# A change to a kernel

A Trainium2 kernel in Tile. Each change is traced through the code before it is run; then its result is given, and at the end why.

## The kernel

This version passes the check below. Parts that the changes do not touch are left out, as marked.

~~~python
from contextlib import ExitStack
import concourse.bass as bass
import concourse.tile as tile
from concourse import mybir
from concourse.bass import ds
from concourse._compat import with_exitstack
F32 = mybir.dt.float32
BF16 = mybir.dt.bfloat16
I32 = mybir.dt.int32
AF = mybir.ActivationFunctionType
OP = mybir.AluOpType
AX = mybir.AxisListType
ET = mybir.EngineType
P = 128
D = 128
H = 4
C = D // H
HW = C + 1
AW = H * HW
RW = AW + H
VW = RW + 1
T = 14
CE = P * T
S = T + 2
G = 4
LN_EPS = 1e-5
FAR = float(1 << 20)
LOW = -3e37
@with_exitstack
def gnn_kernel(ctx: ExitStack, tc: tile.TileContext, a: dict, out: bass.AP):
    nc = tc.nc
    N = out.shape[0]
    E = a["edge_attr_128"].shape[0]
    NCH = a["dst_rows"].shape[0]
    NB = -(-N // P)
    groups = [(c, min(G, NCH - c)) for c in range(0, NCH - G, G)]
    last = groups[-1][0] + groups[-1][1]
    groups += [(c, 1) for c in range(last, NCH)]
    group_of = {c: (g, c - g[0]) for g in groups for c in range(g[0], g[0] + g[1])}
    const = ctx.enter_context(tc.tile_pool(name="const", bufs=1))
    dram = ctx.enter_context(tc.tile_pool(name="dram", bufs=1, space=bass.MemoryType.DRAM))
    flag = const.tile([1, 1], I32, name="flag")
    n0i = const.tile([1, NCH + 1], I32, name="n0i")
    nc.sync.dma_start(n0i, a["n0_row"])
    srcs = const.tile([P, NCH, T], I32, name="srcs")
    rel = const.tile([P, NCH, T], F32, name="rel")
    same = const.tile([P, NCH, S], F32, name="same")
    lastf = const.tile([P, NCH, T], BF16, name="lastf")
    thru = const.tile([P, NCH, 2], F32, name="thru")
    nid = const.tile([P, NCH], F32, name="nid")
    khot = const.tile([P, NCH], F32, name="khot")
    pcol = const.tile([P, 1], F32, name="pcol")
    nc.sync.dma_start(pcol, a["c_col"])
    ones = const.tile([P, 1], F32, name="ones")
    nc.vector.memset(ones, 1.0)
    ident = const.tile([P, P], F32, name="ident")
    nc.sync.dma_start(ident, a["c_ident"])
    wlr = const.tile([P, 2, D], F32, name="wlr")
    nc.sync.dma_start(wlr[:, 0, :], a["L0_gnn_W_l"])
    nc.sync.dma_start(wlr[:, 1, :], a["L0_gnn_W_r"])
    xl_d = dram.tile([NB * P, D], F32, name="xl_d")
    x1_d = dram.tile([NB * P + P, D], F32, name="x1_d")
    with tc.tile_pool(name="pw", bufs=1) as pw, tc.tile_pool(name="pv", bufs=2) as pv, \
            tc.tile_pool(name="pp", bufs=2, space=bass.MemoryType.PSUM) as pp:
        dsth = pw.tile([P, NCH, S], I32, name="dsth")
        nc.scalar.dma_start(dsth, a["dst_halo"].rearrange("p (c s) -> p c s", s=S))
        n0b = pw.tile([P, 2, NCH + 1], I32, name="n0b")
        nc.scalar.dma_start(n0b[:, 0, :], a["n0_row"].to_broadcast([P, NCH + 1]))
        nc.scalar.dma_start(n0b[:, 1, :NCH], a["dl_row"].to_broadcast([P, NCH]))
        nc.scalar.dma_start(srcs, a["src_lay"].rearrange("p (c t) -> p c t", t=T))
        n0f = pw.tile([P, NCH + 1], F32, name="n0f")
        nc.vector.tensor_copy(n0f, n0b[:, 0, :])
        dlf = pw.tile([P, NCH], F32, name="dlf")
        nc.vector.tensor_copy(dlf, n0b[:, 1, :NCH])
        bad = pw.tile([P, 4], F32, name="bad")
        kd = pw.tile([P, NCH], F32, name="kd")
        nc.vector.tensor_sub(kd, n0f[:, 1:], n0f[:, :NCH])
        nc.vector.tensor_scalar(khot, kd, pcol, None, op0=OP.is_equal)
        nc.vector.tensor_scalar(nid, n0f[:, :NCH], pcol, None, op0=OP.add)
        odd = pw.tile([P, 3, NCH], F32, name="odd")
        nc.vector.tensor_scalar(odd[:, 0, :], kd, 1.0, None, op0=OP.is_lt)
        nc.vector.tensor_scalar(odd[:, 1, :], kd, float(P - 1), None, op0=OP.is_gt)
        nc.vector.tensor_tensor(odd[:, 2, :NCH - 1], dlf[:, :NCH - 1], n0f[:, 1:NCH], op=OP.is_gt)
        nc.vector.tensor_scalar(odd[:, 2, NCH - 1:], n0f[:, NCH - 2:NCH - 1], float(N - P), None,
                                op0=OP.is_gt)
        nc.vector.tensor_reduce(bad[:, 0:1], odd.rearrange("p k c -> p (k c)"), axis=AX.X, op=OP.max)
        dstf = pw.tile([P, NCH, S], F32, name="dstf")
        nc.vector.tensor_copy(dstf, dsth)
        down = pw.tile([P, NCH, S - 1], F32, name="down")
        nc.vector.tensor_tensor(down, dstf[:, :, :S - 1], dstf[:, :, 1:], op=OP.is_gt)
        nc.vector.tensor_reduce(bad[:, 1:2], down.rearrange("p c s -> p (c s)"), axis=AX.X, op=OP.max)
        nc.vector.tensor_max(bad[:, 2:3], bad[:, 0:1], bad[:, 1:2])
        pb = pp.tile([1, 1], F32, name="pb", bufs=1)
        nc.tensor.matmul(pb, bad[:, 2:3], ones, start=True, stop=True)
        nc.vector.tensor_scalar(flag, pb, 0.0, None, op0=OP.is_equal)
        nc.vector.memset(same[:, :, 0:1], 0.0)
        nc.vector.tensor_tensor(same[:, :, 1:], dstf[:, :, :S - 1], dstf[:, :, 1:], op=OP.is_equal)
        nc.vector.tensor_scalar(lastf, same[:, :, 2:], -1.0, 1.0, op0=OP.mult, op1=OP.add)
        nc.vector.tensor_sub(rel, dstf[:, :, 1:T + 1],
                             n0f[:, :NCH, None].to_broadcast([P, NCH, T]))
        nc.vector.tensor_tensor(thru[:, :, 0], dstf[:, :, 0], dstf[:, :, T], op=OP.is_equal)
        nc.vector.tensor_tensor(thru[:, :, 1], dstf[:, :, 1], dstf[:, :, T + 1], op=OP.is_equal)
        nc.vector.tensor_scalar(thru, thru, -1.0, -LOW, op0=OP.add, op1=OP.mult)
        XG = 7
        x_of = a["x_pad"][:NB * P, :].rearrange("(p g) d -> p g d", g=NB)
        xl_of = xl_d[:, :].rearrange("(p g) d -> p g d", g=NB)
        for b0 in range(0, NB, XG):
            n = min(XG, NB - b0)
            xt = pv.tile([P, XG, D], F32, name="xt", bufs=3)
            nc.sync.dma_start(xt[:, :n], x_of[:, b0:b0 + n, :])
            xs = pv.tile([P, XG, D], F32, name="xs", bufs=3)
            for j0 in range(0, n, 4):
                m = min(4, n - j0)
                pT = pp.tile([P, 4, P], F32, name="pT")
                for j in range(m):
                    nc.tensor.transpose(pT[:, j, :], xt[:, j0 + j, :], ident)
                xT = pv.tile([P, 4, P], F32, name="xT")
                nc.scalar.copy(xT[:, :m], pT[:, :m])
                pl = pp.tile([P, 4, D], F32, name="pl")
                for j in range(m):
                    nc.tensor.matmul(pl[:, j, :], xT[:, j, :], wlr[:, 0, :], start=True, stop=True)
                nc.vector.tensor_copy(xs[:, j0:j0 + m], pl[:, :m])
            nc.sync.dma_start(xl_of[:, b0:b0 + n, :], xs[:, :n])
    fits = nc.values_load(flag[0:1, 0:1], min_val=0, max_val=1)
    with tc.If(fits > 0) as cond:
        fast_path(tc, a, out, locals())
    with cond.Else():
        general_path(tc, a, out)
@with_exitstack
def fast_path(ctx: ExitStack, tc: tile.TileContext, a: dict, out: bass.AP, g: dict):
    nc = tc.nc
    N, E, NCH, groups, group_of = (g[k] for k in ("N", "E", "NCH", "groups", "group_of"))
    n0i, srcs, rel, same, lastf, thru, nid, khot, pcol, ident, wlr, xl_d, x1_d = (g[k] for k in (
        "n0i", "srcs", "rel", "same", "lastf", "thru", "nid", "khot", "pcol", "ident", "wlr",
        "xl_d", "x1_d"))
    ctx.enter_context(tc.manual_schedule())
    cp = ctx.enter_context(tc.tile_pool(name="fc", bufs=1))
    iota = cp.tile([P, 1, P], F32, name="iota")
    nc.sync.dma_start(iota[:, 0, :], a["c_iota"][:, :P].to_broadcast([P, P]))
    rows = {}
    for name in ("L0_gnn_bias", "L0_gnn_ln_gamma", "L0_gnn_ln_beta", "L1_gnn_b2"):
        rows[name] = cp.tile([P, 1, D], F32, name=name)
        nc.sync.dma_start(rows[name][:, 0, :], a[name].to_broadcast([P, D]))
    w12 = cp.tile([P, 2, D], F32, name="w12")
    nc.sync.dma_start(w12[:, 0, :], a["L1_gnn_W1"])
    nc.sync.dma_start(w12[:, 1, :], a["L1_gnn_W2"])
    b1 = cp.tile([P, 1], F32, name="b1")
    nc.sync.dma_start(b1, a["L1_gnn_b1"])
    att = cp.tile([P, 1], F32, name="att")
    nc.sync.dma_start(att, a["L0_gnn_att"])
    heads = cp.tile([P, H], F32, name="heads")
    nc.sync.dma_start(heads, a["c_heads"])
    attm = cp.tile([P, H], F32, name="attm")
    nc.vector.tensor_scalar(attm, heads, att, None, op0=OP.mult)
    eps = cp.tile([P, 1], F32, name="eps")
    nc.vector.memset(eps, LN_EPS)
    eps2 = cp.tile([P, 1], F32, name="eps2")
    x1w = cp.tile([P, NCH, D], F32, name="x1w")
    def first_node(c, most=N):
        return nc.values_load(n0i[0:1, c:c + 1], engines=[ET.SP], min_val=0, max_val=most)
    def gather(pool, table, c):
        got = pool.tile([P, T, D], F32, name="got", bufs=4)
        for t in range(T):
            nc.gpsimd.indirect_dma_start(
                out=got[:, t, :], out_offset=None, in_=table[:N, :],
                in_offset=bass.IndirectOffsetOnAxis(ap=srcs[:, c, t:t + 1], axis=0))
        return got
    nrel = cp.tile([P, NCH, T], BF16, name="nrel")
    nc.vector.tensor_scalar(nrel, rel, -1.0, -FAR, op0=OP.mult, op1=OP.max)
    def edge_by_node(od, c, t0, m):
        for t in range(t0, t0 + m):
            nc.scalar.activation(od[:, t, :], iota[:, 0, :], AF.Abs, bias=nrel[:, c, t:t + 1])
        nc.scalar.activation(od[:, t0:t0 + m, :], od[:, t0:t0 + m, :], AF.Relu, bias=1.0, scale=-1.0)
    def layernorm(w, of, n):
        st = w.tile([P, G, 6], F32, name="st")
        mv = w.tile([P, G, 2], F32, name="mv")
        for j in range(n):
            nc.vector.bn_stats(st[:, j, :], of[:, j, :])
            nc.vector.bn_aggr(mv[:, j, :], st[:, j, :])
        sd = w.tile([P, G], F32, name="sd")
        nc.scalar.activation(sd[:, :n], mv[:, :n, 1], AF.Sqrt, bias=eps)
        nc.vector.reciprocal(sd[:, :n], sd[:, :n])
        for j in range(n):
            nc.vector.tensor_scalar(of[:, j, :], of[:, j, :], mv[:, j, 0:1], sd[:, j:j + 1],
                                    op0=OP.subtract, op1=OP.mult)
    with tc.tile_pool(name="ew", bufs=2) as ew, \
            tc.tile_pool(name="ep", bufs=1, space=bass.MemoryType.PSUM) as ep:
        quads = [(t, min(4, T - t)) for t in range(0, T, 4)]
        pairs = [(c, min(2, NCH - c)) for c in range(0, NCH, 2)]
        keep = []
        for i in range(2):
            mask = ew.tile([P, H * S + 1], F32, name=f"mask{i}", bufs=1)
            nc.vector.memset(mask[:, H * S:], LOW)
            rf = ew.tile([H, P + 1], F32, name=f"rf{i}", bufs=1)
            nc.vector.memset(rf[:, 0:1], LOW)
            rb = ew.tile([H, P + 1], F32, name=f"rb{i}", bufs=1)
            nc.vector.memset(rb[:, P:], LOW)
            keep.append((mask, rf, rb))
        live = {}
        def put(name, c, tile_):
            live[name, c] = tile_
            return tile_
        def load0(c):
            row = put("row", c, ew.tile([P, CE], I32, name="row"))
            for t0, m in quads:
                nc.sync.dma_start(row[:, t0 * P:(t0 + m) * P],
                                  a["dst_rows"][c:c + 1, t0 * P:(t0 + m) * P].to_broadcast([P, m * P]))
            if c % 2 == 0:
                put("x", c, ew.tile([P, 2, D], F32, name="xg", bufs=5))
            nc.sync.dma_start(live["x", c - c % 2][:, c % 2, :], a["x_pad"][ds(first_node(c), P), :])
        def nodes1(c):
            pn = put("pn", c, ep.tile([P, 4, P], F32, name="pn"))
            nc.tensor.transpose(pn[:, 0, :], live["x", c - c % 2][:, c % 2, :], ident)
            xT = put("xT", c, ew.tile([P, P], F32, name="xT"))
            nc.scalar.copy(xT, pn[:, 0, :])
        def nodes2(c):
            pn, xT = live.pop(("pn", c)), live.pop(("xT", c))
            nc.tensor.matmul(pn[:, 1, :], wlr[:, 0, :], xT, start=True, stop=False)
            nc.tensor.matmul(pn[:, 1, :], wlr[:, 1, :], xT, start=False, stop=True)
            nc.tensor.matmul(pn[:, 2:4, :], xT, wlr, start=True, stop=True)
            lks = put("lks", c, ew.tile([P, P], F32, name="lks"))
            nc.scalar.mul(lks, pn[:, 1, :], 0.2)
            nc.vector.tensor_max(lks, pn[:, 1, :], lks)
            sr = put("sr", c, ew.tile([P, RW + H], F32, name="sr", bufs=4))
            hd = sr[:, :AW].rearrange("p (h c) -> p h c", h=H)
            nc.vector.memset(hd[:, :, C:], 1.0)
            parts = put("parts", c, ew.tile([P, 3, D], BF16, name="parts"))
            nc.scalar.copy(parts[:, 0, :], pn[:, 3, :])
            nc.scalar.copy(hd[:, :, :C], pn[:, 2, :].rearrange("p (h c) -> p h c", h=H))
            put("pn", c, pn)
        def parts2(c):
            parts = live["parts", c]
            r1 = put("r1", c, ew.tile([P, D], F32, name="r1"))
            nc.vector.tensor_sub(r1, live.pop(("pn", c))[:, 3, :], parts[:, 0, :])
            nc.scalar.copy(parts[:, 1, :], r1)
        def parts3(c):
            parts = live["parts", c]
            nc.vector.tensor_sub(parts[:, 2, :], live.pop(("r1", c)), parts[:, 1, :])
        def nodes3(c):
            pm = ep.tile([P, 4 * P], F32, name="pm", bufs=2)
            nc.tensor.matmul(pm[:, :H], live.pop(("lks", c)), attm, start=True, stop=True)
            nc.vector.tensor_copy(live["sr", c][:, AW:RW], pm[:, :H])
        def node_by_edge(c, q):
            if q == 0:
                put("odt", c, ew.tile([P, CE], BF16, name="odt"))
            t0, m = quads[q]
            nc.vector.tensor_scalar(live["odt", c][:, t0 * P:(t0 + m) * P],
                                    live["row", c][:, t0 * P:(t0 + m) * P], nid[:, c:c + 1], None,
                                    op0=OP.is_equal)
        def products(c, q):
            t0, m = quads[q]
            ph = put("ph", (c, q), ep.tile([P, 4 * P], F32, name="ph", bufs=3))
            parts, odt, got = live["parts", c], live["odt", c], live["got", c]
            for k in range(3):
                nc.tensor.matmul(ph[:, :m * P], parts[:, k, :], odt[:, t0 * P:(t0 + m) * P],
                                 start=(k == 0), stop=False)
            for t in range(m):
                nc.tensor.matmul(ph[:, t * P:(t + 1) * P], got[:, t0 + t, :], ident,
                                 start=False, stop=(t == m - 1))
        def leaky(c, q):
            t0, m = quads[q]
            ph = live.pop(("ph", (c, q)))
            lk = put("lk", (c, q), ew.tile([P, 4 * P], F32, name="lk", bufs=3))
            nc.scalar.mul(lk[:, :m * P], ph[:, :m * P], 0.2)
            nc.vector.tensor_max(lk[:, :m * P], ph[:, :m * P], lk[:, :m * P])
        def away(c, t0, t1):
            if t0 == 0:
                put("od", c, ew.tile([P, T, P], F32, name="od"))
            for t in range(t0, t1):
                nc.scalar.activation(live["od", c][:, t, :], iota[:, 0, :], AF.Abs,
                                     bias=nrel[:, c, t:t + 1])
        def edge_by_node0(c):
            od = live["od", c]
            nc.scalar.activation(od, od, AF.Relu, bias=1.0, scale=-1.0)
        def scores(c, q):
            t0, m = quads[q]
            if q == 0:
                put("sc", c, ep.tile([P, H, T], F32, name="sc"))
            lk = live.pop(("lk", (c, q)))
            for t in range(m):
                nc.tensor.matmul(live["sc", c][:, :, t0 + t], lk[:, t * P:(t + 1) * P], attm,
                                 start=True, stop=True)
        def scan(o, m, d):
            nc.vector.tensor_tensor_scan(o, m, d, LOW, op0=OP.add, op1=OP.max)
        def weights1(c):
            mask, rf, rb = keep[c % 2]
            s = put("s", c, ew.tile([P, H * S], F32, name="s"))
            sv = s.rearrange("p (h s) -> p h s", h=H)
            nc.vector.memset(sv[:, :, 0:S:S - 1], LOW)
            nc.vector.tensor_scalar(mask[:, :H * S].rearrange("p (h s) -> p h s", h=H),
                                    same[:, c, None, :].to_broadcast([P, H, S]), -1.0, -LOW,
                                    op0=OP.add, op1=OP.mult)
            nc.scalar.copy(sv[:, :, 1:T + 1], live.pop(("sc", c)))
            fwd = put("fwd", c, ew.tile([P, H * S], F32, name="fwd"))
            bwd = put("bwd", c, ew.tile([P, H * S], F32, name="bwd"))
            scan(fwd, mask[:, :H * S], s)
            scan(bwd[:, ::-1], mask[:, :0:-1], s[:, ::-1])
        def weights2(c):
            fwd, bwd = live["fwd", c], live["bwd", c]
            pt = put("pt", c, ep.tile([P, 4 * P], F32, name="pm", bufs=2)[:H].rearrange(
                "h (k p) -> h k p", k=4))
            for i in range(2):
                nc.tensor.transpose(pt[:, 2 + i, :], thru[:, c, i:i + 1].to_broadcast([P, H]), ident)
            nc.tensor.transpose(pt[:, 0, :], fwd[:, T::S], ident)
            nc.tensor.transpose(pt[:, 1, :], bwd[:, 1::S], ident)
            rm = put("rm", c, ew.tile([H, 2, P], F32, name="rm"))
            nc.scalar.copy(rm, pt[:, 2:4, :])
        def weights3(c):
            mask, rf, rb = keep[c % 2]
            pt, rm = live.pop(("pt", c)), live.pop(("rm", c))
            scan(rf[:, 1:], rm[:, 0, :], pt[:, 0, :])
            scan(rb[:, P - 1::-1], rm[:, 1, ::-1], pt[:, 1, ::-1])
        def weights4(c):
            mask, rf, rb = keep[c % 2]
            pm = put("pm", c, ep.tile([P, 4 * P], F32, name="pm", bufs=2))
            nc.tensor.transpose(pm[:, :H], rf[:, :P], ident[:H, :H])
            nc.tensor.transpose(pm[:, H:2 * H], rb[:, 1:], ident[:H, :H])
        def weights5(c):
            mask, rf, rb = keep[c % 2]
            pm, s, fwd, bwd = (live.pop((k, c)) for k in ("pm", "s", "fwd", "bwd"))
            sv = s.rearrange("p (h s) -> p h s", h=H)
            nc.vector.tensor_copy(sv[:, :, 0:S:S - 1],
                                  pm[:, :2 * H].rearrange("p (k h) -> p h k", h=H))
            scan(fwd, mask[:, :H * S], s)
            scan(bwd[:, ::-1], mask[:, :0:-1], fwd[:, ::-1])
            mv = bwd.rearrange("p (h s) -> p h s", h=H)[:, :, 1:T + 1]
            arg = ew.tile([P, H, T], F32, name="arg")
            nc.vector.tensor_sub(arg, sv[:, :, 1:T + 1], mv)
            v = put("val", c, ew.tile([P, T, VW], F32, name="val"))
            vh = v[:, :, :AW].rearrange("p t (h c) -> p t h c", h=H)
            nc.scalar.activation(vh[:, :, :, C], arg.rearrange("p h t -> p t h"), AF.Exp)
            nc.scalar.copy(v[:, :, RW], lastf[:, c, :])
            nc.vector.tensor_mul(v[:, :, AW:RW], mv.rearrange("p h t -> p t h"),
                                 lastf[:, c, :, None].to_broadcast([P, T, H]))
        def messages(c, q):
            t0, m = quads[q]
            vh = live["val", c][:, t0:t0 + m, :AW].rearrange("p t (h c) -> p t h c", h=H)
            nc.vector.tensor_mul(vh[:, :, :, :C],
                                 live["got", c][:, t0:t0 + m, :].rearrange("p t (h c) -> p t h c", h=H),
                                 vh[:, :, :, C:].to_broadcast([P, m, H, C]))
        def sums(c):
            ps = put("ps", c, ep.tile([P, VW], F32, name="ps"))
            v, od = live.pop(("val", c)), live.pop(("od", c))
            for t in range(T):
                nc.tensor.matmul(ps, od[:, t, :], v[:, t, :], start=(t == 0), stop=(t == T - 1))
        def merge1(c):
            ps, sr = live["ps", c], live["sr", c]
            none = ew.tile([P, 1], F32, name="none")
            nc.vector.tensor_scalar(none, ps[:, RW:], -1.0, -LOW, op0=OP.add, op1=OP.mult)
            nc.vector.tensor_scalar(sr[:, RW:], ps[:, AW:RW], none, None, op0=OP.add)
            rec = put("rec", c, ew.tile([P, RW], F32, name="rec"))
            nc.vector.tensor_max(rec[:, AW:], sr[:, AW:RW], sr[:, RW:])
            fall = put("fall", c, ew.tile([P, 2, H], F32, name="fall"))
            nc.vector.tensor_sub(fall, sr[:, AW:].rearrange("p (k h) -> p k h", h=H),
                                 rec[:, None, AW:].to_broadcast([P, 2, H]))
            nc.scalar.activation(fall, fall, AF.Exp)
        def merge2(c):
            ps, sr, rec, fall = (live.pop((k, c)) for k in ("ps", "sr", "rec", "fall"))
            part = ew.tile([P, H, HW], F32, name="part")
            rv = rec[:, :AW].rearrange("p (h c) -> p h c", h=H)
            nc.vector.tensor_mul(part, ps[:, :AW].rearrange("p (h c) -> p h c", h=H),
                                 fall[:, 1, :, None].to_broadcast([P, H, HW]))
            nc.vector.tensor_mul(rv, sr[:, :AW].rearrange("p (h c) -> p h c", h=H),
                                 fall[:, 0, :, None].to_broadcast([P, H, HW]))
            nc.vector.tensor_add(rv, rv, part)
            rd = ew.tile([P, H], F32, name="rd")
# ... lines 367 to 370 left out
        def carry(c):
            if c + 1 < NCH:
                pc = put("pc", c, ep.tile([P, 4 * P], F32, name="pm", bufs=2))
                nc.tensor.matmul(pc[0:1, :RW], khot[:, c:c + 1], live.pop(("rec", c)), start=True,
                                 stop=True)
                nc.vector.tensor_copy(live["sr", c + 1][0:1, :RW], live.pop(("pc", c))[0:1, :RW])
        def stats(k, i):
            c0, n = pairs[k]
            st = ew.tile([P, 2, 6], F32, name="st")
            mv = live["mv", k + i]
            for j in range(n):
                nc.vector.bn_stats(st[:, j, :], x1w[:, c0 + j, :])
                nc.vector.bn_aggr(mv[:, 2 * i + j, :], st[:, j, :])
        def norm(k, i):
            c0, n = pairs[k]
            mv, sd = live["mv", k + i], live["sd", k + i]
            for j in range(n):
                o = x1w[:, c0 + j, :]
                nc.vector.tensor_scalar(o, o, mv[:, 2 * i + j, 0:1], sd[:, 2 * i + j:2 * i + j + 1],
                                        op0=OP.subtract, op1=OP.mult)
        def both(k, name):
            c0, n = pairs[k]
            xb = ew.tile([P, 2, D], F32, name="xb")
            nc.vector.tensor_add(xb[:, :n], live["x", c0][:, :n], rows[name].to_broadcast([P, n, D]))
            return x1w[:, c0:c0 + n, :], xb[:, :n], n
        def new_mv(k):
            mv = put("mv", k, ew.tile([P, 4, 2], F32, name="mv"))
            nc.vector.memset(mv, 1.0)
        def norm1a(k):
            if k == 0:
                new_mv(k)
            o, xb, n = both(k, "L0_gnn_bias")
            nc.vector.tensor_add(o, o, xb)
            stats(k, 0)
        def roots(k):
            sd = put("sd", k, ew.tile([P, 4], F32, name="sd"))
            nc.scalar.activation(sd, live["mv", k][:, :, 1], AF.Sqrt, bias=eps)
            nc.scalar.activation(eps2, eps, AF.Exp)
            nc.vector.reciprocal(sd, sd)
        def norm1b(k):
            new_mv(k + 1)
            norm(k, 0)
            o, xb, n = both(k, "L0_gnn_ln_beta")
            nc.vector.tensor_mul(o, o, rows["L0_gnn_ln_gamma"].to_broadcast([P, n, D]))
            nc.vector.tensor_add(o, o, xb)
            stats(k, 1)
        def norm2(k):
            norm(k, 1)
            c0, n = pairs[k]
            for c in range(c0, c0 + n):
                nc.sync.dma_start(x1_d[ds(first_node(c), P), :], x1w[:, c, :])
        load0(0)
        load0(1)
        put("got", 0, gather(ew, xl_d, 0))
        nodes1(0)
        nodes2(0)
# ... lines 427 to 431 left out
        for c in range(NCH + 2):
# ... lines 433 to 436 left out
            if nxt:
                put("got", c + 1, gather(ew, xl_d, c + 1))
            if on:
                products(c, 0)
# ... lines 441 to 513 left out
    with tc.tile_pool(name="gw", bufs=2) as gw, \
            tc.tile_pool(name="gp", bufs=1, space=bass.MemoryType.PSUM) as gp:
        eas, gots, hs, ods = {}, {}, {}, {}
        def load1(c):
            ea = gw.tile([P, T, D], F32, name="ea", bufs=3)
            left = E - c * CE
            if left >= CE:
                nc.sync.dma_start(ea, a["edge_attr_128"][c * CE:(c + 1) * CE, :].rearrange(
                    "(p t) d -> p t d", t=T))
            else:
                full, more = left // T, left % T
                nc.vector.memset(ea, 0.0)
# ... lines 526 to 531 left out
        def edges1(c):
            ods[c] = gw.tile([P, T, P], F32, name="od")
            for t in range(0, T, 7):
                edge_by_node(ods[c], c, t, 7)
        def sums1(c):
            ea, got, od = eas.pop(c), gots.pop(c), ods.pop(c)
            ps = gp.tile([P, D], F32, name="ps", bufs=2)
            for t in range(T):
                nc.tensor.matmul(ps, od[:, t, :], ea[:, t, :], start=(t == 0), stop=False)
                nc.tensor.matmul(ps, od[:, t, :], got[:, t, :], start=False, stop=(t == T - 1))
            grp, j = group_of[c]
            if j == 0:
                hs[grp] = gw.tile([P, G, D], F32, name="h")
# ... lines 545 to 548 left out
            if c + 1 < NCH:
                ns = gw.tile([P, D], F32, name="ns")
                nc.scalar.copy(ns, ps)
                pc = gp.tile([1, D], F32, name="pc", bufs=2)
# ... lines 553 to 556 left out
        def finish1(grp):
            c0, n = grp
            h, x1 = hs.pop(grp), x1w[:, c0:c0 + n, :]
            pT = gp.tile([P, G, P], F32, name="pT")
            for j in range(n):
                nc.tensor.transpose(pT[:, j, :], h[:, j, :], ident)
            hT = gw.tile([P, G, P], F32, name="hT")
            nc.scalar.copy(hT[:, :n], pT[:, :n])
            pu = gp.tile([P, G, P], F32, name="pu")
            nc.tensor.matmul(pu[:, :n], w12[:, 0, :], hT[:, :n], start=True, stop=True)
            z = gw.tile([P, G, P], F32, name="z")
# ... lines 568 to 570 left out
            po = gp.tile([P, G, D], F32, name="po")
# ... lines 572 to 574 left out
            y = gw.tile([P, G, D], F32, name="y")
            nc.vector.tensor_add(y[:, :n], po[:, :n], x1)
            layernorm(gw, y, n)
            for j in range(n):
# ... lines 579 to 581 left out
                else:
                    rows_i = gw.tile([P, 1], I32, name="rows_i", bufs=1)
                    nc.vector.tensor_copy(rows_i, nid[:, c:c + 1])
                    nc.gpsimd.indirect_dma_start(
                        out=out[:, :], out_offset=bass.IndirectOffsetOnAxis(ap=rows_i[:, 0:1], axis=0),
                        in_=y[:, j, :], in_offset=None, bounds_check=N - 1, oob_is_err=False)
        load1(0)
        load1(1)
# ... lines 590 to 599 left out
def general_path(ctx: ExitStack, tc: tile.TileContext, a: dict, out: bass.AP):
    nc = tc.nc
    T, U, LOW = 4, 16, -1e38
    CE, SW = P * T, AW + D
    N = out.shape[0]
    E = a["edge_attr_128"].shape[0]
    NB = -(-N // P)
    NCH = -(-E // CE)
    K = -(-NCH // P)
    assert E >= CE and NB <= P and K * P <= 512
    VMAX = NB * NCH
    VROWS = -(-(VMAX + U) // 512) * 512
    G = 7
    groups = [(b, min(G, NB - b)) for b in range(0, NB, G)]
    const = ctx.enter_context(tc.tile_pool(name="const", bufs=1))
    state = ctx.enter_context(tc.tile_pool(name="state", bufs=1))
    dram = ctx.enter_context(tc.tile_pool(name="dram", bufs=1, space=bass.MemoryType.DRAM))
    xl_d = dram.tile([NB * P, D], F32, name="xl_d")
    xr_d = dram.tile([(NB + 1) * P, D], F32, name="xr_d")
    x1_d = dram.tile([NB * P, D], F32, name="x1_d")
    tbl_d = dram.tile([1, VROWS * 4], I32, name="tbl_d")
    ident = const.tile([P, P], F32, name="ident")
    nc.sync.dma_start(ident, a["c_ident"])
    identb = const.tile([P, P], BF16, name="identb")
    nc.vector.tensor_copy(identb, ident)
    iota = const.tile([P, 512], F32, name="iota")
    nc.sync.dma_start(iota, a["c_iota"].to_broadcast([P, 512]))
    first = const.tile([P, NB + 1], F32, name="first")
    nc.sync.dma_start(first, a["c_first"].to_broadcast([P, NB + 1]))
    pcol = const.tile([P, 1], F32, name="pcol")
    nc.sync.dma_start(pcol, a["c_col"])
    nid = const.tile([P, NB + 1], F32, name="nid")
    nc.vector.tensor_scalar(nid, first, pcol, None, op0=OP.add)
    wl = const.tile([P, D], F32, name="wl")
    wr = const.tile([P, D], F32, name="wr")
    w1 = const.tile([P, D], F32, name="w1")
    w2 = const.tile([P, D], F32, name="w2")
# ... lines 637 to 639 left out
    for name in ("L0_gnn_bias", "L0_gnn_ln_gamma", "L0_gnn_ln_beta", "L1_gnn_b2"):
        rows[name] = const.tile([P, 1, D], F32, name=name)
        nc.sync.dma_start(rows[name][:, 0, :], a[name].to_broadcast([P, D]))
    b1 = const.tile([P, 1], F32, name="b1")
    nc.sync.dma_start(b1, a["L1_gnn_b1"])
    att = const.tile([P, 1], F32, name="att")
    nc.sync.dma_start(att, a["L0_gnn_att"])
    heads = const.tile([P, H], F32, name="heads")
    nc.sync.dma_start(heads, a["c_heads"])
    attm = const.tile([P, H], F32, name="attm")
    nc.vector.tensor_scalar(attm, heads, att, None, op0=OP.mult)
    attb = const.tile([P, H, P], F32, name="attb")
    for h in range(H):
        nc.vector.tensor_copy(attb[:, h, :], attm[:, h:h + 1].to_broadcast([P, P]))
    eps = const.tile([P, 1], F32, name="eps")
    nc.vector.memset(eps, LN_EPS)
    acc = state.tile([P, NB + 1, SW], F32, name="acc")
    mx = state.tile([P, NB + 1, H], F32, name="mx")
    vis = state.tile([1, 1], I32, name="vis")
# ... lines 659 to 661 left out
    def rows_of(t, b, n):
        return t[b * P:(b + n) * P, :].rearrange("(g p) d -> p g d", p=P)
    with tc.tile_pool(name="vw", bufs=1) as vw, \
            tc.tile_pool(name="vp", bufs=1, space=bass.MemoryType.PSUM) as vp:
        dd = vw.tile([P, K, CE], I32, name="dd")
        nc.vector.memset(dd[:, K - 1, :], -1)
        for k in range(K):
            n = min(P, NCH - k * P)
            nc.sync.dma_start(dd[:n, k, :], a["dst_pad"][:, k * P * CE:(k * P + n) * CE].rearrange(
                "o (c e) -> (o c) e", e=CE))
        ends = vw.tile([P, 2, K], F32, name="ends")
        nc.vector.tensor_reduce(ends[:, 1, :], dd, axis=AX.X, op=OP.max)
        none = vw.tile([P, K, CE], F32, name="none")
        nc.vector.tensor_scalar(none, dd, 0.0, FAR, op0=OP.is_lt, op1=OP.mult)
        nc.vector.tensor_add(none, none, dd)
        nc.vector.tensor_reduce(ends[:, 0, :], none, axis=AX.X, op=OP.min)
        spread = []
        for s in range(2):
            ps = vp.tile([P, K * P], F32, name=f"ends{s}")
# ... lines 681 to 685 left out
        lim = vw.tile([P, 2], F32, name="lim")
        nc.vector.tensor_scalar(lim[:, 1:2], pcol, float(P), None, op0=OP.mult)
        nc.vector.tensor_scalar(lim[:, 0:1], lim[:, 1:2], float(P - 1), None, op0=OP.add)
        ov = vw.tile([P, K * P], F32, name="ov")
        ov2 = vw.tile([P, K * P], F32, name="ov2")
# ... lines 691 to 693 left out
        blk = vw.tile([P, 5], F32, name="blk")
        lo, hi, cnt, end, beg = (blk[:NB, i:i + 1] for i in range(5))
        nc.vector.scalar_tensor_tensor(ov2[:NB], iota[:NB, :K * P], -FAR, ov[:NB],
                                       op0=OP.add, op1=OP.mult)
        nc.vector.tensor_reduce(lo, ov2[:NB], axis=AX.X, op=OP.min)
        nc.vector.tensor_scalar(lo, lo, FAR, None, op0=OP.add)
        nc.vector.scalar_tensor_tensor(ov2[:NB], iota[:NB, :K * P], 1.0, ov[:NB],
                                       op0=OP.add, op1=OP.mult)
        nc.vector.tensor_reduce(hi, ov2[:NB], axis=AX.X, op=OP.max)
        nc.vector.tensor_sub(cnt, hi, lo)
        nc.vector.tensor_scalar(cnt, cnt, 0.0, None, op0=OP.max)
        upto = vw.tile([P, P], F32, name="upto")
        nc.vector.tensor_scalar(upto, iota[:, :P], pcol, None, op0=OP.is_ge)
        pe = vp.tile([P, 2], F32, name="pe")
# ... lines 708 to 710 left out
        wt = vw.tile([P, 2], F32, name="wt")
        nc.vector.tensor_sub(wt[:NB, 0:1], lo, beg)
        nc.vector.memset(wt[:, 1:2], 1.0)
        pt = vp.tile([1, 2], F32, name="pt")
        nc.tensor.matmul(pt[0:1, 0:1], cnt, wt[:NB, 1:2], start=True, stop=True)
        nc.vector.tensor_copy(vis, pt[0:1, 0:1])
        place = vw.tile([P, 512], F32, name="place")
        nc.vector.tensor_copy(place, iota)
        nv = nc.values_load(vis[0:1, 0:1], min_val=0, max_val=VMAX)
        with tc.For_i(0, nv + U, 512) as v0:
            past = vw.tile([P, 512], F32, name="past")
            here = vw.tile([P, 512], F32, name="here")
# ... lines 723 to 725 left out
            pc = vp.tile([1, 512], F32, name="pc")
            pb = vp.tile([1, 512], F32, name="pb")
            nc.tensor.matmul(pc, wt[:NB, 0:1], here[:NB], start=True, stop=True)
            nc.tensor.matmul(pb, wt[:NB, 1:2], past[:NB], start=True, stop=True)
            ch = vw.tile([1, 512], F32, name="ch")
            nc.vector.tensor_add(ch, pc, place[0:1])
            nc.vector.tensor_scalar(ch, ch, float(NCH - 1), float(CE), op0=OP.min, op1=OP.mult)
            row = vw.tile([1, 512, 4], I32, name="row")
            nc.vector.tensor_copy(row[:, :, 0], ch)
            nc.vector.tensor_scalar(row[:, :, 1], ch, float(E - CE), None, op0=OP.min)
            nc.vector.tensor_scalar(row[:, :, 2], pb, float(P), None, op0=OP.mult)
            nc.vector.tensor_copy(row[:, :, 3], pb)
            nc.sync.dma_start(tbl_d[0:1, ds(v0 * 4, 2048)], row.rearrange("o v f -> o (v f)"))
            nc.vector.tensor_scalar(place, place, 512.0, None, op0=OP.add)
    with tc.tile_pool(name="aw", bufs=2) as aw, \
            tc.tile_pool(name="ap", bufs=1, space=bass.MemoryType.PSUM) as ap:
        zero = const.tile([P, D], F32, name="zero")
        nc.vector.memset(zero, 0.0)
        nc.sync.dma_start(xr_d[NB * P:(NB + 1) * P, :], zero)
        for b0 in range(0, NB, 4):
            n = min(4, NB - b0)
            xt = aw.tile([P, 4, D], F32, name="xt", bufs=3)
            nc.sync.dma_start(xt[:, :n], rows_of(a["x_pad"], b0, n))
            pT = ap.tile([P, 4, P], F32, name="pT", bufs=2)
            for j in range(n):
                nc.tensor.transpose(pT[:, j, :], xt[:, j, :], ident)
            xT = aw.tile([P, 4, P], F32, name="xT")
            nc.scalar.copy(xT[:, :n], pT[:, :n])
            pl = ap.tile([P, 4, D], F32, name="pl", bufs=2)
            pr = ap.tile([P, 4, D], F32, name="pr")
# ... lines 756 to 758 left out
            ph = ap.tile([P, 4, P], F32, name="ph", bufs=2)
            nc.tensor.matmul(ph[:, :n], wl, xT[:, :n], start=True, stop=False)
            nc.tensor.matmul(ph[:, :n], wr, xT[:, :n], start=False, stop=True)
            xls = aw.tile([P, 4, D], F32, name="xls")
            xrs = aw.tile([P, 4, D], F32, name="xrs")
# ... lines 764 to 771 left out
            s02 = aw.tile([P, 4, P], F32, name="s02")
            nc.scalar.mul(s02[:, :n], ph[:, :n], 0.2)
            lk = aw.tile([P, 4, P], F32, name="lk")
            nc.vector.tensor_max(lk[:, :n], ph[:, :n], s02[:, :n])
            pm = ap.tile([P, 4, H], F32, name="pm")
# ... lines 777 to 779 left out
    def visit_loop(body):
        with tc.tile_pool(name="ew", bufs=3) as ew, \
                tc.tile_pool(name="ep", bufs=1, space=bass.MemoryType.PSUM) as ep:
            n_visits = nc.values_load(vis[0:1, 0:1], min_val=0, max_val=VMAX)
            with tc.For_i(0, n_visits, U) as i:
                cur = ew.tile([1, 4 * U], I32, name="cur", bufs=1)
                nc.sync.dma_start(cur, tbl_d[0:1, ds(i * 4, 4 * U)])
                for u in range(U):
                    body(ew, ep, cur, u)
    def load(cur, u, f, engine, most):
        return nc.values_load(cur[0:1, 4 * u + f:4 * u + f + 1], engines=[engine],
                              min_val=0, max_val=most)
    def edges_of(ew, table, row):
        src = ew.tile([P, T], I32, name="src", bufs=4)
        dst = ew.tile([P, T], I32, name="dst", bufs=4)
        for t, name in ((src, "src_pad"), (dst, "dst_pad")):
            nc.sync.dma_start(t, a[name][0:1, ds(row, CE)].rearrange("o (p t) -> (o p) t", t=T))
        got = ew.tile([P, T, D], F32, name="got", bufs=4)
        for t in range(T):
            nc.gpsimd.indirect_dma_start(
                out=got[:, t, :], out_offset=None, in_=table[:, :],
                in_offset=bass.IndirectOffsetOnAxis(ap=src[:, t:t + 1], axis=0))
        return dst, got
    def edge_by_node(ew, dst, blk):
        rel = ew.tile([P, T], F32, name="rel")
        nc.vector.tensor_scalar(rel, dst, first[:, ds(blk, 1)], None, op0=OP.subtract)
        sel = ew.tile([P, T, P], F32, name="sel")
        for t in range(T):
            nc.vector.tensor_scalar(sel[:, t, :], iota[:, :P], rel[:, t:t + 1], None, op0=OP.is_equal)
        return sel
    def visit0(ew, ep, cur, u):
# ... lines 811 to 815 left out
        dstb = ew.tile([P, CE], I32, name="dstb")
        nc.sync.dma_start(dstb, a["dst_pad"][0:1, ds(row, CE)].to_broadcast([P, CE]))
        xr = ew.tile([P, D], F32, name="xr")
        nc.sync.dma_start(xr, xr_d[ds(brow, P), :])
        val = ew.tile([P, T, SW], F32, name="val", bufs=4)
# ... lines 821 to 823 left out
        selT = ew.tile([P, T, P], F32, name="selT")
        off = ew.tile([P, T * P], BF16, name="off")
# ... lines 826 to 829 left out
        ph = ep.tile([P, CE], F32, name="ph", bufs=2)
# ... lines 831 to 834 left out
        s02 = ew.tile([P, CE], F32, name="s02")
        nc.scalar.mul(s02, ph, 0.2)
        lk = ew.tile([P, CE], F32, name="lk")
        nc.vector.tensor_max(lk, ph, s02)
        red = ew.tile([P, H], F32, name="red")
        for h in range(H):
            pm = ep.tile([P, CE], F32, name="pm", bufs=3)
            nc.tensor.matmul(pm, attb[:, h, :], lk, start=True, stop=False)
            nc.tensor.matmul(pm, identb, off, start=False, stop=True)
            nc.vector.tensor_reduce(red[:, h:h + 1], pm, axis=AX.X, op=OP.max)
        old = mx[:, ds(blk, 1), :].rearrange("p o h -> p (o h)")
        new = ew.tile([P, H], F32, name="new")
        neg = ew.tile([P, H], F32, name="neg")
        fall = ew.tile([P, H], F32, name="fall")
# ... lines 849 to 852 left out
        keep = ew.tile([P, H], F32, name="keep")
        nc.scalar.activation(keep, fall, AF.Exp)
        pw = ep.tile([P, T, H], F32, name="pw")
# ... lines 856 to 858 left out
        arg = ew.tile([P, T, H], F32, name="arg")
        nc.vector.tensor_scalar(arg, pw, 0.0, None, op0=OP.min)
        wgt = ew.tile([P, T, H], F32, name="wgt")
        nc.scalar.activation(wgt, arg, AF.Exp)
# ... lines 863 to 867 left out
        ps = ep.tile([P, SW], F32, name="ps")
# ... lines 869 to 875 left out
    def layernorm(w, to, of, n):
        st = w.tile([P, G, 6], F32, name="st")
        mv = w.tile([P, G, 2], F32, name="mv")
        for j in range(n):
            nc.vector.bn_stats(st[:, j, :], of[:, j, :])
            nc.vector.bn_aggr(mv[:, j, :], st[:, j, :])
        sd = w.tile([P, G], F32, name="sd")
        nc.scalar.activation(sd[:, :n], mv[:, :n, 1], AF.Sqrt, bias=eps)
        nc.vector.reciprocal(sd[:, :n], sd[:, :n])
        for j in range(n):
            nc.vector.tensor_scalar(to[:, j, :], of[:, j, :], mv[:, j, 0:1], sd[:, j:j + 1],
                                    op0=OP.subtract, op1=OP.mult)
    with tc.tile_pool(name="fw", bufs=2) as fw:
        for b0, n in groups:
            xt = fw.tile([P, G, D], F32, name="xt", bufs=3)
            nc.sync.dma_start(xt[:, :n], rows_of(a["x_pad"], b0, n))
            sums = acc[:, b0:b0 + n, :AW].rearrange("p b (h c) -> p b h c", h=H)
            rd = fw.tile([P, G, H], F32, name="rd")
            nc.vector.reciprocal(rd[:, :n], acc[:, b0:b0 + n, C:AW:HW])
            o = fw.tile([P, G, D], F32, name="o")
            nc.vector.tensor_mul(o[:, :n].rearrange("p b (h c) -> p b h c", h=H), sums[:, :, :, :C],
                                 rd[:, :n, :, None].to_broadcast([P, n, H, C]))
            xb = fw.tile([P, G, D], F32, name="xb")
            nc.gpsimd.tensor_add(xb[:, :n], xt[:, :n], rows["L0_gnn_bias"].to_broadcast([P, n, D]))
            nc.vector.tensor_add(o[:, :n], o[:, :n], xb[:, :n])
            y = fw.tile([P, G, D], F32, name="y")
            layernorm(fw, y, o, n)
            xb2 = fw.tile([P, G, D], F32, name="xb2")
# ... lines 904 to 909 left out
    def visit1(ew, ep, cur, u):
        row = load(cur, u, 0, ET.SP, (NCH - 1) * CE)
        blk = load(cur, u, 3, ET.DVE, NB)
        dst, got = edges_of(ew, x1_d, row)
        sel = edge_by_node(ew, dst, blk)
        ps = ep.tile([P, D], F32, name="ps", bufs=3)
        for t in range(T):
            nc.tensor.matmul(ps, sel[:, t, :], got[:, t, :], start=(t == 0), stop=(t == T - 1))
        mine = acc[:, ds(blk, 1), AW:].rearrange("p o s -> p (o s)")
        nc.vector.tensor_add(mine, mine, ps)
    visit_loop(visit1)
    with tc.tile_pool(name="gw", bufs=2) as gw, \
            tc.tile_pool(name="gp", bufs=2, space=bass.MemoryType.PSUM) as gp:
        for b0, n in groups:
            x1 = acc[:, b0:b0 + n, :D]
            h = gw.tile([P, G, D], F32, name="h")
            nc.vector.scalar_tensor_tensor(h[:, :n], x1, 2.0, acc[:, b0:b0 + n, AW:],
                                           op0=OP.mult, op1=OP.add)
            xb = gw.tile([P, G, D], F32, name="xb")
            nc.gpsimd.tensor_add(xb[:, :n], x1, rows["L1_gnn_b2"].to_broadcast([P, n, D]))
            y = gw.tile([P, G, D], F32, name="y")
            for j0 in range(0, n, 4):
                m = min(4, n - j0)
                pT = gp.tile([P, 4, P], F32, name="pT")
                for j in range(m):
                    nc.tensor.transpose(pT[:, j, :], h[:, j0 + j, :], ident)
                hT = gw.tile([P, 4, P], F32, name="hT")
                nc.scalar.copy(hT[:, :m], pT[:, :m])
                pu = gp.tile([P, 4, P], F32, name="pu")
                nc.tensor.matmul(pu[:, :m], w1, hT[:, :m], start=True, stop=True)
                z = gw.tile([P, 4, P], F32, name="z")
# ... lines 941 to 943 left out
                po = gp.tile([P, 4, D], F32, name="po")
# ... lines 945 to 947 left out
            layernorm(gw, y, y, n)
            full = min(n, N // P - b0)
            if full:
                nc.sync.dma_start(rows_of(out, b0, full), y[:, :full])
# ... lines 952 to 954 left out
def inputs_of(inputs):
# ... lines 956 to 961 left out
    cut = (nch - 1) * gce
    got = {
        "x_pad": np.concatenate([x, np.zeros((nb * P + P - n, D), x.dtype)]),
        "src_pad": np.concatenate([src[:cut], np.zeros(tail, src.dtype), src[cut:]])[None],
# ... lines 966 to 970 left out
    for k in ("L0_gnn_W_l", "L0_gnn_W_r", "L1_gnn_W1", "L1_gnn_W2"):
        got[k] = np.ascontiguousarray(inputs[k])
    for k in ("L0_gnn_bias", "L0_gnn_ln_gamma", "L0_gnn_ln_beta", "L1_gnn_b2"):
        got[k] = np.ascontiguousarray(inputs[k]).reshape(1, D)
    fast = -(-e // CE)
    more = fast * CE - e
    src2 = np.concatenate([src, np.zeros(more, src.dtype)]).reshape(fast, P, T)
    dst2 = np.concatenate([dst, np.full(more, int(FAR), dst.dtype)]).reshape(fast, CE)
    got["src_lay"] = np.ascontiguousarray(src2.transpose(1, 0, 2)).reshape(P, -1)
    ends = np.concatenate([np.full((fast, 1), -1, dst.dtype), dst2,
                           np.full((fast, 1), int(FAR), dst.dtype)], axis=1)
    got["dst_halo"] = np.concatenate([ends[:, None, p * T:p * T + S] for p in range(P)], axis=1)
    got["dst_halo"] = np.ascontiguousarray(got["dst_halo"].transpose(1, 0, 2)).reshape(P, -1)
    got["dst_rows"] = np.ascontiguousarray(dst2.reshape(fast, P, T).transpose(0, 2, 1)).reshape(fast, -1)
    got["n0_row"] = np.concatenate([np.zeros(1, dst.dtype), dst2[1:, 0], np.full(1, n, dst.dtype)])[None]
    got["dl_row"] = np.ascontiguousarray(dst2[:, -1])[None]
    got["c_ident"] = np.eye(P, dtype=np.float32)
    got["c_iota"] = np.arange(512, dtype=np.float32)[None]
    got["c_first"] = np.arange(0, (nb + 1) * P, P, dtype=np.float32)[None]
    got["c_col"] = np.arange(P, dtype=np.float32)[:, None]
    got["c_heads"] = np.kron(np.eye(H), np.ones((C, 1))).astype(np.float32)
    return got, n
def build(arrays, n):
    import concourse.bacc as bacc
    nc = bacc.Bacc("TRN2", target_bir_lowering=False, num_devices=1)
    args = {k: nc.dram_tensor(f"in_{k}", v.shape, mybir.dt.from_np(v.dtype), kind="ExternalInput").ap()
            for k, v in arrays.items()}
    out = nc.dram_tensor("out_0", (n, D), F32, kind="ExternalOutput").ap()
    with tile.TileContext(nc) as tc:
        gnn_kernel(tc, args, out)
    return nc
def kernel(**inputs):
    from concourse.bass_utils import run_bass_kernel_spmd
    arrays, n = inputs_of(inputs)
    nc = build(arrays, n)
    r = run_bass_kernel_spmd(nc, [{f"in_{k}": v for k, v in arrays.items()}], core_ids=[0])
    return r.results[0]["out_0"]
~~~

## The check

Each version is built for the chip and then run in the instruction-level simulator with its race detector on. The run must end, and the outputs must be finite and agree with the reference within bounds. A version can fail by a data race, a semaphore race, a deadlock, NaN or inf, wrong values, a read of memory that it has not written, or a refusal by the build. The simulator fills memory that was never written with NaN and refuses most reads of bytes that still belong to an earlier tile. Tile gives a tile its slot at its first write; tiles of one tag take their slots in the order in which the code first writes them, while other ready work may be reordered; a deadlock over slots is found when the kernel is built.

## Change 1, to the kernel above

~~~diff
--- before.py
+++ after.py
@@ -160,10 +160,11 @@
         return nc.values_load(n0i[0:1, c:c + 1], engines=[ET.SP], min_val=0, max_val=most)
     def gather(pool, table, c):
         got = pool.tile([P, T, D], F32, name="got", bufs=4)
+        n = min(P, -(-(E - c * CE) // T)) if NCH > 4 else P
         for t in range(T):
             nc.gpsimd.indirect_dma_start(
-                out=got[:, t, :], out_offset=None, in_=table[:N, :],
-                in_offset=bass.IndirectOffsetOnAxis(ap=srcs[:, c, t:t + 1], axis=0))
+                out=got[:n, t, :], out_offset=None, in_=table[:N, :],
+                in_offset=bass.IndirectOffsetOnAxis(ap=srcs[:n, c, t:t + 1], axis=0))
         return got
     nrel = cp.tile([P, NCH, T], BF16, name="nrel")
     nc.vector.tensor_scalar(nrel, rel, -1.0, -FAR, op0=OP.mult, op1=OP.max)
~~~

### Trace

1. The single hunk, in `gather`, adds `n = min(P, ceil((E - c*CE)/T))` when `NCH > 4` and `P` otherwise. It narrows the destination to `got[:n, t, :]` and the index column to `srcs[:n, c, t:t+1]`. It touches SBUF tag `got` ([128, 14, 128] fp32, `bufs=4`) and the GpSimd indirect DMAs. It adds no tile, PSUM bank or instruction.

2. Values of `n`, with `T = 14`, `CE = 1792` and `NCH = fast = ceil(e/CE)`.
 - For c = 0, 1 and any middle c ≤ NCH-2, `E - c*CE > 1792`, so the ceiling exceeds 128 and `n = 128`. These trips are unchanged.
 - For c = NCH-1, `left = E - (NCH-1)*1792` lies in 1..1792. `n = ceil(left/14)` is 128 only when left ≥ 127·14+1 = 1779, which is 14 of the 1792 possible remainders.
 - E is not printed. As an illustration, E = 80000 gives NCH = 45, left = 1152, n = 83.

3. Is `NCH > 4` taken? `groups = [... for c in range(0, NCH - G, G)]` is followed by `groups[-1]`. With G = 4 and NCH ≤ 4 the list is empty and indexing it fails. The passing version builds, so NCH ≥ 5 and the narrowing formula always applies.

4. Does the narrowing drop a real edge? `src2` is `reshape(fast, P, T)`, so edge `c*CE + p*T + t` sits on partition p. Partitions 0..n-1 cover `n*14 ≥ left` edges. Only padding edges (src 0, dst `FAR`) are dropped, so every real row still arrives.

5. Are the new operands legal? Both slices start at partition 0 in SBUF and have the same count n, and the DMA is still issued from GpSimd, the queue the Trainium skill ("DMA: Bandwidth & Descriptors") gives for indirect transfers. The element counts on both sides match, n rows of 128. The name `n` is local to `gather`, and `E` is unpacked from `g` at the top of `fast_path`.

6. Who writes `got[n:128]` of the last chunk's tile? `gather` allocates the tile and its DMAs are the only printed writers. The `memset(ea, 0.0)` in `load1` belongs to tag `ea`. Under the name `got`, partitions n..127 of that tile are therefore never written.

7. Who reads them first? `products(c, q)` has `nc.tensor.matmul(ph[:, t * P:(t + 1) * P], got[:, t0 + t, :], ident, ...)`. The stationary operand is `got[:, t0+t, :]` over all 128 partitions, with no slice by n. For c = NCH-1, q = 0, t = 0 this reads `got[0:128, 0, :]`, which includes the unwritten partitions.

8. What do those bytes hold? One `got` tile is made per chunk, in order 0, 1, ..., and there are four slots. Tiles 0 to 3 can fill the four slots with all 128 partitions written. Tile 4 and later reuse a slot. Since NCH-1 ≥ 4, the last tile normally lands in a slot that an earlier chunk's `got` filled in full. Partitions n..127 still belong to that earlier tile, and the simulator refuses such a read. If the slot were fresh, the bytes would be never-written memory, which is the same class of fault.

9. Does masking close the suspicion? Padding edges carry dst `FAR`, so their `od` rows are zero in `sums`, and finite stale data would contribute nothing to the numbers. That covers the values only. The access in step 7 occurs before any mask and is refused for ownership of the bytes, whatever they contain.

10. Remaining readers. `messages` reads `live["got", c][:, t0:t0 + m, :]` on all partitions. `sums1` reads `got[:, t, :]` on all partitions as the moving operand, from pool `gw`. Both come later than step 7 and have the same gap. The lines of `load1` and the driver loops that call `gather` for the second layer are left out.

11. Ordering and slots. The number of DMAs per tile stays 14 and allocation order is unchanged, so no new slot cycle forms. Tile tracks the narrowed writes against the matmul reads, and the slot is handed over only after the earlier tile's release. No unordered pair appears.

12. Is the path run? `fast_path` runs when `flag` is 1, which depends on the drawn edges being sorted and on chunk spans of 1..127 nodes. These values are not printed. The branch is built for that layout, and `general_path` has its own `edges_of`, which is untouched.

13. Weighing. The first fault met is the read in `products(NCH-1, 0)` of `got` partitions n..127, on every schedule, provided the fast path runs and the last chunk has fewer than 1779 edges. Never-written bytes in a fresh slot rank below it. A pass needs left ≥ 1779 or the general path. The forecast is a refused read of bytes still held by an earlier tile.

Verdict before the run: it reads memory that it has not written, or goes out of bounds (chance of passing: 6 in 100).

### Result

The version read memory that it had not written, or went out of bounds.

~~~text
RuntimeError: Attempt to read data for sbuf tensor got_27995 (id: 3115) accessed memory that's potentially conflicting with
  - got_27012 (line 162, id: 3007)
~~~

## Trying a fix

Steps 6 to 8 found this fault: got_27995 (id 3115) is the short last tile, and its unwritten partitions still belong to got_27012 (id 3007), allocated at line 162 in gather. Only that older tile has a line. Filling the tile inside gather serves products, messages and sums1.

~~~diff
--- before.py
+++ after.py
@@ -162,4 +162,6 @@
         got = pool.tile([P, T, D], F32, name="got", bufs=4)
         n = min(P, -(-(E - c * CE) // T)) if NCH > 4 else P
+        if n < P:
+            nc.vector.memset(got, 0.0)
         for t in range(T):
             nc.gpsimd.indirect_dma_start(
~~~

The memset writes all 128 partitions before the narrowed DMAs, so every reader finds owned, finite bytes; FAR edges then add zero to the sums. Tile orders each DMA behind the memset, as load1 does for ea. The new risk is a slot wait on the vector queue under manual_schedule: a deadlock if the older tile's messages came later. The loop bound NCH + 2 makes a lag of at most two chunks likely, which four slots cover. Chance of passing: 88 in 100.

The patched version passed the check.

The run confirms that filling the tile cures the refusal and that the vector-queue slot wait closes no deadlock; the patched version was not run on a chip. The narrowed DMAs stay. The memset also covers rows below `n`, so each narrowed DMA waits for it. The comparison with `ea`, the lag of the older tile's `messages` and the claim that `gather` makes the tiles that `sums1` reads lean on left-out lines.

## Why change 1 failed

The deciding rule is the checker's, stated under "The check": the simulator refuses most reads of bytes that still belong to an earlier tile, the read in `products` among them. Before the change, `out=got[:, t, :]` wrote all 128 partitions of every tile, so each full-partition read was covered.

On a chip (not run) a slot last filled by an earlier `got` holds finite rows, and padding edges carry dst `FAR`, so their `od` rows are zero in `sums` and `sums1`; the output would likely be unharmed, and only the checker objects.

The trace in hindsight. Steps 6 to 8 decided it, and they hold. The result settles the doubts of steps 2 and 12: the failure needs `n < P`, so the fast path ran and the last chunk held fewer than 1779 edges. It also settles step 8: the slot was reused, not fresh. The order of tiles in that step is printed in the calls `gather(ew, xl_d, 0)` and `gather(ew, xl_d, c + 1)`.

The message does not name the reading instruction of step 13; the printed data flow puts `products` before `messages` on one tile, since `messages` needs `val`, which needs the scores made from the results of `products`.

To carry over. When a change narrows the write into a rotating tile to `[:n]` for a tail chunk, list every reader of that tile and check that each is narrowed too or that the remainder is written under the new tile. Masking the values later does not make the read legal for the checker.
